# A change to a kernel

A Trainium2 kernel in raw Bass. Each change is traced through the code before it is run; then its result is given, and at the end why.

## The inputs

From the reference program:

~~~python
kernel_name = 'mk_macaron_d2_jaxref_r8_f95d7f'
~~~

The reference program's inputs, by name, type and shape:

~~~text
L0_attn_x: float32 [32, 256, 128]
L0_attn_Wq: float32 [128, 128]
L0_attn_bq: float32 [128]
L0_attn_Wd: float32 [128, 32]
L0_attn_bd: float32 [32]
L0_attn_Wu: float32 [32, 256]
L0_attn_bu: float32 [256]
L0_attn_Wo: float32 [128, 128]
L0_attn_bo: float32 [128]
L0_ffn_weight: float32 [128, 128]
L0_ffn_aux_weight1: float32 [128, 128]
L0_ffn_aux_weight2: float32 [128, 128]
L0_ffn_bias: float32 [128]
L1_attn_Q: float32 [64, 128, 16]
L1_attn_K: float32 [64, 128, 16]
L1_attn_V: float32 [64, 128, 16]
L1_attn_W: float32 [128, 64, 16]
L1_ffn_w_freq_real: float32 [128, 128]
L1_ffn_w_freq_imag: float32 [128, 128]
L1_ffn_bias: float32 [128]
~~~

## The kernel

This version passes the check below. Parts that the changes do not touch are left out, as marked.

~~~python
import concourse.bass as bass
import numpy as np
from concourse import mybir
from contextlib import ExitStack
F32 = mybir.dt.float32
F32R = mybir.dt.float32r
BF16 = mybir.dt.bfloat16
ALU = mybir.AluOpType
ACT = mybir.ActivationFunctionType
AX = mybir.AxisListType
B, T, D = 32, 256, 128
P = 128
TILES = B * T // P
BT = T // P
G = 16
GT = TILES // G
GB = B // G
GW = GT * D
H0, R = 16, 32
E0 = D // H0
H, DQ, DV = 16, 64, 64
PAIRS = H // 2
EPS = 1e-5
Z_EPS = 1e-6
MASKED = -3.0e38
SCORE_SCALE = 1.0 / D
OUT_SCALE = 1.0 / H
LEAD = 5
class Count:
    def __init__(self, i, step=1, base=0):
        self.i, self.step, self.base = i, step, base
    def __add__(self, n):
        return Count(self.i, self.step, self.base + n)
    __radd__ = __add__
    def __sub__(self, n):
        return self + -n
    def __mul__(self, n):
        return Count(self.i, self.step * n, self.base * n)
    __rmul__ = __mul__
def count(n):
    return n.i * n.step + n.base if isinstance(n, Count) else n
def phases(eng, plan, early={}):
    def turn(stages, t):
        for lead, f in stages:
            if 0 <= t + lead < G:
                f(t + lead, (t + lead) % 2)
    last = (G - LEAD) // 2
    before = []
    for stages in plan:
        for t in range(-LEAD, 2):
            if t < 0:
                turn(before, G + t)
            if t in early and not before:
                early[t]()
            turn(stages, t)
        with eng.Fori(1, last) as i:
            for j in range(2):
                for lead, f in stages:
                    f(Count(i, 2, j + lead), (j + lead) % 2)
        for t in range(2 * last, G - LEAD):
            turn(stages, t)
        before = stages
    for t in range(G - LEAD, G):
        turn(before, t)
def batches(eng, batch):
    batch(0, 0, first=True)
    batch(1, 1)
    with eng.Fori(1, B // 2 - 1) as i:
        for j in range(2):
            batch(Count(i, 2, j), j)
    batch(B - 2, 0)
    batch(B - 1, 1, last=True)
def has_batch(b):
    return isinstance(b, Count) or b < B
def above_0(n):
    return isinstance(n, Count) or n > 0
def build(nc, x, Wq, bq, Wd, bd, Wu, bu, Wo, bo, W1, W2, W3, ffn_bias, Q, K, V, W, w_re, w_im, fft_bias, dft, out):
    ctx = ExitStack()
    with ctx:
        def sb(name, shape, dt=F32):
            return ctx.enter_context(nc.sbuf_tensor(name, shape, dt))
        def sem(name):
            return ctx.enter_context(nc.semaphore(name))
        x_all = sb("x_all", [P, TILES * D])
        ident = sb("ident", [P, P])
        mask = sb("mask", [P, T])
        ones_bf = sb("ones_bf", [P, 512], BF16)
        head_mask = sb("head_mask", [P, GB, P])
        wq_s = sb("wq_s", [P, D]); wd_s = sb("wd_s", [P, R]); wu_s = sb("wu_s", [R, 2 * D])
        bd_s = sb("bd_s", [R, 1]); wo_s = sb("wo_s", [P, D])
        w123_s = sb("w123_s", [P, 3, D]); wre_s = sb("wre_s", [P, D]); wim_s = sb("wim_s", [P, D])
        dft_s = sb("dft_s", [P, 3, D])
        rows = sb("rows", [1, 6 * D])
        BQ, FFN_B, FFT_B, BO_B, KV_B = 0, D, 2 * D, 3 * D, 4 * D
        space = sb("space", [P, 2 * BT * H * DV + 2 * PAIRS * T])
        q_raw, k_raw, v_raw = (space[0:DQ, k * D * H:(k + 1) * D * H] for k in range(3))
        w_raw = space[:, 3 * D * H:3 * D * H + DV * H]
        w_heads = space[:, 3 * D * H + DV * H:3 * D * H + 2 * DV * H]
        wt_s = sb("wt_s", [P, 3, D])
        w23 = sb("w23", [P, D]); wc = sb("wc", [P, D])
        wkv = sb("wkv", [P, 2 * D])
        abT = sb("abT", [P, 2, D]); circ = sb("circ", [P, D])
        bias_bf = sb("bias_bf", [P, 6 * D], BF16)
        kvrow = sb("kvrow", [1, 2 * D])
        rest = sb("rest", [1, 2, 4 * D])
        wqk_hi = sb("wqk_hi", [P, 2, H * DQ], F32R); wqk_lo = sb("wqk_lo", [P, 2, H * DQ], F32R)
        v_hi = sb("v_hi", [P, H * DV], F32R); v_lo = sb("v_lo", [P, H * DV], F32R)
        wz = sb("wz", [P, PAIRS, D])
        half_neg = sb("half_neg", [P, GT]); eps_t = sb("eps_t", [P, GT])
        bst = sb("bst", [P, 2, GT, 6]); mv = sb("mv", [P, 2, GT, 2])
        veps = sb("veps", [P, 2, GT]); rstd = sb("rstd", [P, 2, GT]); minus_1 = sb("minus_1", [P, GT])
        neg_mean = sb("neg_mean", [P, 2, GT]); shift = sb("shift", [P, 2, GT])
        act_pause = sb("act_pause", [P, 2])
        pause = sb("pause", [P, 7])
        z_bst = sb("z_bst", [P, BT, 6]); z_mv = sb("z_mv", [P, BT, 2]); z_veps = sb("z_veps", [P, BT])
        z_rstd = sb("z_rstd", [P, BT]); z_xn = sb("z_xn", [P, BT * D]); z_xT = sb("z_xT", [P, T])
        xn = sb("xn", [P, 2, GW])
        xT = sb("xT", [P, 2, GW])
        th = sb("th", [P, 2, GW])
        eq = sb("eq", [P, GW]); ek = sb("ek", [P, GT, P])
        phq = sb("phq", [P, 2, GW]); phk = sb("phk", [P, GT, P])
        vones = sb("vones", [P, GT, P + 1])
        cbd = sb("cbd", [P, GB, P + H0])
        den = sb("den", [P, GT, H0]); zr = sb("zr", [P, GT, H0])
        y0 = sb("y0", [P, GT, P]); yT0 = sb("yT0", [P, GW])
        x_hi = sb("x_hi", [P, 2, T], F32R); x_lo = sb("x_lo", [P, 2, T], F32R)
        qk_hi = sb("qk_hi", [P, 2, 2, T], F32R); qk_lo = sb("qk_lo", [P, 2, 2, T], F32R)
        neg_max = sb("neg_max", [P, 2, 4]); rsum = sb("rsum", [P, 2, 4]); rinv = sb("rinv", [P, 2, 4])
        pr = sb("pr", [P, 2, 2, 3, P])
        pT = sb("pT", [P, 2, 2, 3, P])
        vv = space[:, 0:2 * BT * H * DV].rearrange("p (r t n) -> p r t n", r=2, t=BT)
        yT = space[:, 2 * BT * H * DV:].rearrange("p (r a t) -> p r a t", r=2, a=PAIRS)
        ps = ctx.enter_context(nc.psum_tensor("ps", [P, 8, 512], F32))
        in_x = [sem(f"in_x{k}") for k in range(3)]; in_ffn = sem("in_ffn")
        in_small = sem("in_small"); in_bias = sem("in_bias"); in_qk = sem("in_qk"); in_vw = sem("in_vw")
        pool_const = sem("pool_const");
        su_pe = sem("su_pe"); su_ev = sem("su_ev"); su_row = sem("su_row"); bias_ready = sem("bias_ready")
        su_hi = sem("su_hi"); su_lo = sem("su_lo"); w_heads_ready = sem("w_heads_ready")
        stats_done = sem("stats_done"); mv_ready = sem("mv_ready")
        pool_step = sem("pool_step"); rstd_ready = sem("rstd_ready")
        shift_ready = sem("shift_ready"); neg_mean_ready = sem("neg_mean_ready")
        xn_ready = sem("xn_ready"); xn_act_ready = sem("xn_act_ready"); tr_done = sem("tr_done"); xT_ready = sem("xT_ready")
        mm_done = sem("mm_done"); th_ready = sem("th_ready"); x_ready = sem("x_ready")
        q_done = sem("q_done"); kv_done = sem("kv_done"); ek_ready = sem("ek_ready"); eq_ready = sem("eq_ready"); v0_ready = sem("v0_ready"); phi_ready = sem("phi_ready")
        ctx_done = sem("ctx_done"); cbd_ready = sem("cbd_ready"); nd_done = sem("nd_done")
        den_ready = sem("den_ready"); zr_ready = sem("zr_ready"); y0_ready = sem("y0_ready"); y0t_done = sem("y0t_done"); yT0_ready = sem("yT0_ready")
        qk_done = sem("qk_done"); qkhi_ready = sem("qkhi_ready"); qklo_ready = sem("qklo_ready")
        s_done = sem("s_done"); max_ready = sem("max_ready"); exp_ready = sem("exp_ready")
        rinv_ready = sem("rinv_ready"); pn_ready = sem("pn_ready"); pt_done = sem("pt_done")
        pTa_ready = sem("pTa_ready"); pTb_ready = sem("pTb_ready")
        pv_done = sem("pv_done"); y_ready = sem("y_ready")
        v_done = sem("v_done"); v_ready = sem("v_ready"); w_done = sem("w_done")
        xhi_ready = sem("xhi_ready"); xlo_ready = sem("xlo_ready")
        z_stats_done = sem("z_stats_done"); z_mv_ready = sem("z_mv_ready"); z_veps_ready = sem("z_veps_ready")
        z_rstd_ready = sem("z_rstd_ready"); z_xn_ready = sem("z_xn_ready"); z_tr_done = sem("z_tr_done")
        z_xT_ready = sem("z_xT_ready"); out_ready = sem("out_ready"); out_done = sem("out_done")
        block = ctx.enter_context(nc.Block())
        FFN_LOADS, SMALL_LOADS, BIAS_LOADS = 3, 8, 5
        X_LOADS = (0, 2, 5, G)
        def xg(g, t=0, n=GT):
            return x_all[:, bass.ds(count(g * GW + t * D), n * D)]
        def xb(b, t=0, n=BT):
            return x_all[:, bass.ds(count(b * (BT * D) + t * D), n * D)]
        LIN_Q, LIN_KV, LIN_C, LIN_N, LIN_O = 1, 2, 4, 5, 7
        kv = ps[:, LIN_KV:LIN_KV + 2, :].rearrange("p b (t n) -> p (b t) n", n=2 * P)
        num_den = ps[:, LIN_N:LIN_N + 2, :].rearrange("p b (t n) -> p (b t) n", n=2 * P)
        BANK_OUT = 5
        V_BANKS, W_BANKS = (4, 7), (0, 6)
        BANK_QK, BANK_S, BANK_X, BANK_T = 0, 1, 5, 6
        FIRST_V_BANKS = (BANK_X, BANK_T, BANK_T + 1, BANK_X)
        y_bank = ps[:, BANK_T + 1, 512 - T:512]
        FFN1, LIN, FFN2, SPEC1 = range(4)
        SOFT = 4 * G
        ACT_TILES = {FFN1: 2, LIN: 2, FFN2: 2, SPEC1: 2}
        LN_TURN, W_TURN, ADD_TURN, V_TURN, Z_TURN = 1, 1, 4, 4, 5
        W_STEPS = ((0, 6), (6, 12), (12, 16))
        QK_SCALES = (SCORE_SCALE, 1.0)
        @block.sync
        def _(sp):
            def tiles_of(a, b0, b1):
                return a[b0:b1].rearrange("b (t p) d -> p (b t) d", p=P)
            for k, w in enumerate((W1, W2, W3)):
                sp.dma_start(w123_s[:, k, :], w).then_inc(in_ffn, 16)
            for loaded, g0, g1 in zip(in_x, X_LOADS, X_LOADS[1:]):
                if g0 == X_LOADS[2]:
                    for dst, src in ((bd_s[:], bd.unsqueeze(1)), (wd_s[:], Wd), (wu_s[:], Wu), (wq_s[:], Wq), (wo_s[:], Wo),
                                     (wre_s[:], w_re), (wim_s[:], w_im), (dft_s[:].rearrange("p a d -> p (a d)"), dft)):
                        sp.dma_start(dst, src).then_inc(in_small, 16)
                sp.dma_start(x_all[:, g0 * GW:g1 * GW].rearrange("p (t d) -> p t d", d=D), tiles_of(x, g0 * GB, g1 * GB)).then_inc(loaded, 16)
            sp.dma_start(q_raw, Q.rearrange("q d h -> q (d h)")).then_inc(in_qk, 16)
            sp.dma_start(k_raw, K.rearrange("q d h -> q (d h)")).then_inc(in_qk, 16)
            sp.dma_start(v_raw, V.rearrange("q d h -> q (d h)")).then_inc(in_vw, 16)
            sp.dma_start(w_raw, W.rearrange("d v h -> d (v h)")).then_inc(in_vw, 16)
            with sp.Fori(0, G) as i:
                g = Count(i)
                sp.wait_ge(out_ready, count(GB * g + GB))
                sp.dma_start(out[bass.ds(count(g * GB), GB)].rearrange("b (t p) d -> p (b t) d", p=P),
                             xg(g).rearrange("p (t d) -> p t d", d=D)).then_inc(out_done, 16)
            sp.wait_ge(out_done, 16 * G)
        @block.gpsimd
        def _(pool):
            nc.gpsimd.memset(ident[:], 0.0).then_inc(pool_step, 1)
            nc.gpsimd.memset(mask[:], 0.0).then_inc(pool_step, 1)
            nc.gpsimd.memset(head_mask[:], 1.0).then_inc(pool_step, 1)
            nc.gpsimd.memset(half_neg[:], -0.5)
            nc.gpsimd.memset(eps_t[:], EPS)
            nc.gpsimd.memset(minus_1[:], -1.0)
            nc.gpsimd.memset(ones_bf[:], 1.0)
            nc.gpsimd.memset(vones[:], 1.0)
            pool.wait_ge(pool_step, 3)
            nc.gpsimd.affine_select(out=ident[:], in_=ident[:], compare_op=ALU.not_equal, fill=1.0, base=0,
                                    pattern=[[-1, P]], channel_multiplier=1).then_inc(pool_const, 1)
            nc.gpsimd.affine_select(out=mask[:], in_=mask[:], compare_op=ALU.is_ge, fill=MASKED, base=P,
                                    pattern=[[-1, T]], channel_multiplier=1).then_inc(pool_const, 1)
            hm = head_mask[:].rearrange("p a (h e) -> p (a h) e", e=E0)
            nc.gpsimd.affine_select(out=hm, in_=hm, compare_op=ALU.is_ge, fill=0.0, base=0,
                                    pattern=[[0, GB], [-E0, H0], [0, E0]], channel_multiplier=1).then_inc(pool_step, 1)
            pool.wait_ge(pool_step, 4)
            nc.gpsimd.affine_select(out=hm, in_=hm, compare_op=ALU.is_ge, fill=0.0, base=E0 - 1,
                                    pattern=[[0, GB], [E0, H0], [0, E0]], channel_multiplier=-1).then_inc(pool_const, 1)
            POOL0 = 4
            def inv_std(n, j, w):
                pool.wait_ge(mv_ready, count(n + 1))
                if above_0(n - 1):
                    pool.wait_ge(xn_ready, count(n - 1))
                if w == GT and above_0(n - 1):
                    pool.wait_ge(xn_act_ready, count(n - 1))
                if w == GT:
                    nc.gpsimd.tensor_tensor(neg_mean[:, j, :], mv[:, j, :, 0], minus_1[:], ALU.mult).then_inc(neg_mean_ready, 1)
                nc.gpsimd.tensor_tensor(veps[:, j, 0:w], mv[:, j, 0:w, 1], eps_t[:, 0:w], ALU.add).then_inc(pool_step, 1)
                pool.wait_ge(pool_step, count(n + (POOL0 + 1)))
                nc.gpsimd.tensor_tensor(rstd[:, j, 0:w], veps[:, j, 0:w], half_neg[:, 0:w], ALU.pow).then_inc(rstd_ready, 1)
                if w == GT:
                    pool.wait_ge(rstd_ready, count(n + 1))
                    pool.wait_ge(neg_mean_ready, count(n + 1))
                    nc.gpsimd.tensor_tensor(shift[:, j, :], neg_mean[:, j, :], rstd[:, j, :], ALU.mult).then_inc(shift_ready, 1)
            def g_inv_std(phase):
                return lambda g, j: inv_std(g + phase * G, j, GT)
            phases(pool, [[(5, g_inv_std(phase))] for phase in (FFN1, LIN, FFN2, SPEC1)])
            def scale_probs(n, j):
                pool.wait_ge(rinv_ready, count(n + 1))
                r = rinv[:, j, :].rearrange("p (h q) -> p h q", h=2)
                nc.gpsimd.tensor_tensor(pr[:, j, :, 0, :], pr[:, j, :, 0, :],
                                        r[:, :, 0:1].to_broadcast([P, 2, P]), ALU.mult)
                nc.gpsimd.tensor_tensor(pr[:, j, :, 1:3, :].rearrange("p h b k -> p h (b k)"),
                                        pr[:, j, :, 1:3, :].rearrange("p h b k -> p h (b k)"),
                                        r[:, :, 1:2].to_broadcast([P, 2, 2 * P]), ALU.mult).then_inc(pn_ready, 1)
            pool.wait_ge(in_vw, 32)
            nc.gpsimd.tensor_copy(w_heads.rearrange("d (h v) -> d h v", h=H),
                                  w_raw.rearrange("d (v h) -> d h v", h=H)).then_inc(w_heads_ready, 1)
            def z_inv_std(b):
                pool.wait_ge(z_mv_ready, count(b + 1))
                if above_0(b):
                    pool.wait_ge(z_xn_ready, count(b))
                nc.gpsimd.tensor_tensor(z_veps[:], z_mv[:, :, 1], eps_t[:, 0:BT], ALU.add).then_inc(z_veps_ready, 1)
                pool.wait_ge(z_veps_ready, count(b + 1))
                nc.gpsimd.tensor_tensor(z_rstd[:], z_veps[:], half_neg[:, 0:BT], ALU.pow).then_inc(z_rstd_ready, 1)
            inv_std(SOFT, 0, BT)
            inv_std(SOFT + 1, 1, BT)
            def batch(b, jb, first=False, last=False):
                for p in range(PAIRS):
                    scale_probs(b * PAIRS + p, p % 2)
                    if p == LN_TURN and has_batch(b + 2):
                        inv_std(b + (SOFT + 2), jb, BT)
                    if p == Z_TURN and not first:
                        z_inv_std(b - 1)
            batches(pool, batch)
            z_inv_std(B - 1)
        @block.vector
        def _(dve):
            nc.vector.memset(bias_bf[:], 0.0)
            nc.vector.memset(kvrow[:], 0.0)
            steps = [0]
            def rowstep(ins):
                steps[0] += 1
                ins.then_inc(su_row, 1)
                dve.wait_ge(su_row, count(steps[0]))
            def split(cur, at, n):
                for part in range(3):
                    piece = bias_bf[32 * part:32 * part + 1, at:at + n]
                    rowstep(nc.vector.tensor_copy(piece, cur))
                    if part < 2:
                        nxt = rest[:, part, 0:n]
                        rowstep(nc.vector.tensor_copy(nxt, piece))
                        rowstep(nc.vector.tensor_tensor(nxt, cur, nxt, ALU.subtract))
                        cur = nxt
            def bias_parts():
                dve.wait_ge(in_bias, 16 * BIAS_LOADS)
                nc.vector.tensor_scalar(rows[:, BQ:BQ + D], rows[:, BQ:BQ + D], 1.0, None, ALU.add)
                rowstep(nc.vector.tensor_scalar(rows[:, FFT_B:FFT_B + D], rows[:, FFT_B:FFT_B + D], 0.5, None, ALU.mult))
                split(rows[:, 0:4 * D], 0, 4 * D)
                nc.vector.memset(kvrow[:, 0:1], 0.0).then_inc(bias_ready, 1)
            def bias_of_keys_values():
                dve.wait_ge(su_pe, 5)
                bu_kv = rows[0:1, KV_B:KV_B + 2 * D].rearrange("p (h s e) -> p s h e", s=2, e=E0)
                for s in range(2):
                    rowstep(nc.vector.tensor_tensor(kvrow[:, s * D:(s + 1) * D].rearrange("p (h e) -> p h e", e=E0),
                                                    ps[0:1, 7, s * D:(s + 1) * D].rearrange("p (h e) -> p h e", e=E0),
                                                    bu_kv[:, s], ALU.add))
                rowstep(nc.vector.tensor_scalar(kvrow[:, 0:D], kvrow[:, 0:D], 1.0, None, ALU.add))
                split(kvrow[:], KV_B, 2 * D)
                nc.vector.memset(rest[:, 0, 0:1], 0.0).then_inc(bias_ready, 1)
            def stats(n, xs, w, j, x_at):
                if above_0(x_at):
                    dve.wait_ge(x_ready, count(x_at))
                for t in range(w):
                    last = nc.vector.bn_stats(bst[:, j, t, :], xs(t))
                last.then_inc(stats_done, 1)
                dve.wait_ge(stats_done, count(n + 1))
                nc.vector.memset(pause[:, 4:5], 0.0)
                for t in range(w):
                    last = nc.vector.bn_aggr(mv[:, j, t, :], bst[:, j, t, :])
                last.then_inc(mv_ready, 1)
            def normalise(n, xs, w, j):
                dve.wait_ge(rstd_ready, count(n + 1))
                if above_0(n - 1):
                    dve.wait_ge(tr_done, count(n - 1))
                for t in range(w):
                    last = nc.vector.tensor_scalar(xn[:, j, t * D:(t + 1) * D], xs(t), mv[:, j, t, 0:1],
                                                   rstd[:, j, t:t + 1], ALU.subtract, ALU.mult)
                last.then_inc(xn_ready, 1)
            def g_stats(phase):
                def f(g, j):
                    if phase == FFN1 and isinstance(g, int) and g in X_LOADS:
                        dve.wait_ge(in_x[X_LOADS.index(g)], 16)
                    stats(g + phase * G, lambda t: xg(g, t, 1), GT, j, 0 if phase == FFN1 else g + ((phase - 1) * G + 1))
                return f
            def g_norm(phase):
                return lambda g, j: normalise(g + phase * G, lambda t: xg(g, t, 1), GT - ACT_TILES[phase], j)
            def add_tanh(k):
                def f(g, j):
                    dve.wait_ge(th_ready, count(g + (k * G + 1)))
                    nc.vector.scalar_tensor_tensor(out=xg(g), in0=th[:, j, :], scalar=0.5, in1=xg(g),
                                                   op0=ALU.mult, op1=ALU.add).then_inc(x_ready, 1)
                return f
            def add_bank(done, base, bank):
                def f(g, j):
                    dve.wait_ge(done, count(g + (base + 1)))
                    nc.vector.tensor_tensor(xg(g), ps[:, bank(j), :], xg(g), ALU.add).then_inc(x_ready, 1)
                return f
            def phi_k(g, j):
                dve.wait_ge(v0_ready, count(g + 1))
                if above_0(g):
                    dve.wait_ge(ctx_done, count(g))
                nc.vector.scalar_tensor_tensor(out=phk[:], in0=ek[:], scalar=1.0, in1=kv[:, :, 0:P],
                                               op0=ALU.min, op1=ALU.max).then_inc(phi_ready, 1)
            def phi_q(g, j):
                dve.wait_ge(eq_ready, count(g + 1))
                if above_0(g - 1):
                    dve.wait_ge(nd_done, count(g - 1))
                nc.vector.scalar_tensor_tensor(out=phq[:, j, :], in0=eq[:], scalar=1.0, in1=ps[:, LIN_Q, :],
                                               op0=ALU.min, op1=ALU.max).then_inc(phi_ready, 1)
# ... lines 353 to 371 left out
            phases(dve, [[(3, g_norm(FFN1)), (5, g_stats(FFN1)), (0, add_tanh(0))],
                         [(3, g_norm(LIN)), (0, z_and_y), (5, g_stats(LIN)), (1, phi_k), (1, phi_q), (1, context_mask),
                          (0, add_bank(mm_done, G, lambda j: LIN_O))],
                         [(3, g_norm(FFN2)), (5, g_stats(FFN2)), (0, add_tanh(1))],
                         [(3, g_norm(SPEC1)), (5, g_stats(SPEC1)), (0, add_bank(mm_done, 3 * G, lambda j: BANK_OUT + j))]],
                   early={-2: bias_parts, 1: bias_of_keys_values})
            def ln_soft_stats(b, j):
                stats(b + SOFT, lambda t: xb(b, t, 1), BT, j, 4 * G)
            def ln_soft_norm(b, j):
                normalise(b + SOFT, lambda t: xb(b, t, 1), BT, j)
            def x_low(b, j):
                dve.wait_ge(xhi_ready, count(b + 1))
                nc.vector.tensor_tensor(x_lo[:, j, :], ps[:, BANK_X, 0:T], x_hi[:, j, :].bitcast(F32), ALU.subtract).then_inc(xlo_ready, 1)
            def qk_low(n, j):
                dve.wait_ge(qkhi_ready, count(n + 1))
                if above_0(2 * n - 2):
                    dve.wait_ge(s_done, count(2 * n - 2))
                nc.vector.tensor_tensor(qk_lo[:, j].rearrange("p s k -> p (s k)"), ps[:, BANK_QK, :],
                                        qk_hi[:, j].rearrange("p s k -> p (s k)").bitcast(F32), ALU.subtract).then_inc(qklo_ready, 1)
            def mask_scores(n, j):
                if above_0(2 * n - 2):
                    dve.wait_ge(exp_ready, count(2 * n - 2))
                for h in range(2):
                    dve.wait_ge(s_done, count(2 * n + (1 + h)))
                    nc.vector.memset(pause[:, 2 * j + h:2 * j + h + 1], 0.0)
                    for qt in range(2):
                        w = (qt + 1) * P
                        o = ps[:, BANK_S + 2 * j + h, qt * P:qt * P + w]
                        last = nc.vector.tensor_tensor_reduce(o, o, mask[:, T - w:T], -1.0, -MASKED, ALU.add, ALU.min,
                                                              neg_max[:, j, 2 * h + qt:2 * h + qt + 1])
                    last.then_inc(max_ready, 1)
            def inv_sum(n, j):
                dve.wait_ge(exp_ready, count(2 * n + 2))
                if above_0(n - 1):
                    dve.wait_ge(pn_ready, count(n - 1))
                nc.vector.reciprocal(rinv[:, j, :], rsum[:, j, :]).then_inc(rinv_ready, 1)
            def probs_T(n, j):
                dve.wait_ge(pt_done, count(n + 1))
                if above_0(n - 1):
                    dve.wait_ge(pv_done, count(n - 1))
                nc.vector.tensor_copy(pT[:, j].rearrange("p h b q -> p (h b q)")[:, 0:512],
                                      ps[:, BANK_T, :]).then_inc(pTa_ready, 1)
            def add_z(b):
                dve.wait_ge(w_done, count(b + 1))
                nc.vector.tensor_tensor(xb(b), ps[:, BANK_X, 0:BT * D], xb(b), ALU.add).then_inc(x_ready, 1)
            def add_spectral(b, w_after):
                dve.wait_ge(w_done, count(w_after))
                nc.vector.tensor_tensor(xb(b), ps[:, BANK_X, BT * D:], xb(b), ALU.add).then_inc(out_ready, 1)
# ... lines 420 to 430 left out
            def z_norm(b):
                dve.wait_ge(z_rstd_ready, count(b + 1))
                if above_0(b):
                    dve.wait_ge(z_tr_done, count(b))
                for t in range(BT):
                    last = nc.vector.tensor_scalar(z_xn[:, t * D:(t + 1) * D], xb(b, t, 1), z_mv[:, t, 0:1],
                                                   z_rstd[:, t:t + 1], ALU.subtract, ALU.mult)
                last.then_inc(z_xn_ready, 1)
            def qk_weights_low():
                for i in range(4):
                    dve.wait_ge(su_hi, count(i + 1))
                    at = slice(512 * (i % 2), 512 * (i % 2) + 512)
                    nc.vector.scalar_tensor_tensor(out=wqk_lo[:, i // 2, at], in0=ps[:, i, :], scalar=QK_SCALES[i // 2],
                                                   in1=wqk_hi[:, i // 2, at].bitcast(F32),
                                                   op0=ALU.mult, op1=ALU.subtract).then_inc(su_lo, 1)
            def v_low():
                for i in range(2):
                    dve.wait_ge(su_hi, count(4 + i + 1))
                    nc.vector.tensor_tensor(v_lo[:, 512 * i:512 * i + 512], ps[:, V_BANKS[i], :],
                                            v_hi[:, 512 * i:512 * i + 512].bitcast(F32), ALU.subtract).then_inc(su_lo, 1)
            ln_soft_stats(0, 0)
            ln_soft_norm(0, 0)
            ln_soft_stats(1, 1)
            qk_weights_low()
            x_low(0, 0)
            v_low()
            ln_soft_norm(1, 1)
            qk_low(0, 0)
            qk_low(1, 1)
            mask_scores(0, 0)
            qk_low(2, 0)
            mask_scores(1, 1)
            def batch(b, jb, first=False, last=False):
                for p in range(PAIRS):
                    n, j = b * PAIRS + p, p % 2
                    if not (first and p == 0):
                        probs_T(n - 1, 1 - j)
                    inv_sum(n, j)
                    if p == LN_TURN and not last:
                        x_low(b + 1, 1 - jb)
                    if p == LN_TURN and has_batch(b + 2):
                        ln_soft_stats(b + 2, jb)
                    if p == LN_TURN + 2 and has_batch(b + 2):
                        ln_soft_norm(b + 2, jb)
                    if p == ADD_TURN and not first:
                        add_z(b - 1)
                        if above_0(b - 1):
                            add_spectral(b - 2, b)
                    if p == Z_TURN and not first:
                        z_stats(b - 1)
                    if p == Z_TURN + 1 and not first:
                        z_norm(b - 1)
                    if not (last and p >= PAIRS - 3):
                        qk_low(n + 3, 1 - j)
                    if not (last and p >= PAIRS - 2):
                        mask_scores(n + 2, j)
            batches(dve, batch)
            probs_T(B * PAIRS - 1, 1)
            add_z(B - 1)
            add_spectral(B - 2, B)
            z_stats(B - 1)
            z_norm(B - 1)
            add_spectral(B - 1, B + 1)
        @block.scalar
        def _(act):
            for done, dst, src in ((in_bias, rows[:, FFN_B:FFN_B + D], ffn_bias.unsqueeze(0)), (in_bias, rows[:, BQ:BQ + D], bq.unsqueeze(0)),
                                   (in_bias, rows[:, FFT_B:FFT_B + D], fft_bias.unsqueeze(0)),
                                   (in_bias, rows[:, BO_B:BO_B + D], bo.unsqueeze(0)), (in_bias, rows[:, KV_B:KV_B + 2 * D], bu.unsqueeze(0))):
                act.dma_start(dst, src).then_inc(done, 16)
            act.wait_ge(su_pe, 1)
            nc.scalar.copy(wt_s[:, 0:2, :].rearrange("p a d -> p (a d)"), ps[:, 0, 0:2 * D]).then_inc(su_ev, 1)
            act.wait_ge(su_pe, 2)
            nc.scalar.copy(w23[:], ps[:, 2, 0:D]).then_inc(su_ev, 1)
            act.wait_ge(su_pe, 3)
            nc.scalar.copy(wc[:], ps[:, 3, 0:D]).then_inc(su_ev, 1)
            def small_out():
                act.wait_ge(su_pe, 4)
                nc.scalar.copy(wt_s[0:R, 2, :], ps[0:R, 2, 0:D])
                nc.scalar.copy(abT[:, 0, :], ps[:, 3, 0:D])
                nc.scalar.mul(abT[:, 1, :], ps[:, 3, D:2 * D], -1.0).then_inc(su_ev, 1)
                act.wait_ge(su_pe, 5)
                nc.scalar.copy(wkv[:], ps[:, 4, 0:2 * D])
                nc.scalar.mul(circ[:], ps[:, 2, D:2 * D], 0.5 / D).then_inc(su_ev, 1)
            def qk_weights_high():
                for i in range(4):
                    act.wait_ge(su_pe, count(6 + i))
                    nc.scalar.mul(wqk_hi[:, i // 2, 512 * (i % 2):512 * (i % 2) + 512], ps[:, i, :], QK_SCALES[i // 2]).then_inc(su_hi, 1)
            def v_high():
                for i in range(2):
                    act.wait_ge(su_pe, count(10 + i))
                    nc.scalar.copy(v_hi[:, 512 * i:512 * i + 512], ps[:, V_BANKS[i], :]).then_inc(su_hi, 1)
            def w_out():
                for i in range(2):
                    act.wait_ge(su_pe, count(12 + i))
                    nc.scalar.mul(wz[:, 4 * i:4 * i + 4, :].rearrange("p h d -> p (h d)"), ps[:, W_BANKS[i], :], OUT_SCALE).then_inc(su_ev, 1)
            def act_norm(phase):
                def f(g, j):
                    n = g + phase * G
                    act.wait_ge(shift_ready, count(n + 1))
                    if above_0(n - 1):
                        act.wait_ge(tr_done, count(n - 1))
                    nc.scalar.copy(act_pause[:, j:j + 1], shift[:, j, 0:1])
                    for t in range(GT - ACT_TILES[phase], GT):
                        last = nc.scalar.activation(xn[:, j, t * D:(t + 1) * D], xg(g, t, 1), ACT.Identity,
                                                    bias=shift[:, j, t:t + 1], scale=rstd[:, j, t:t + 1])
                    last.then_inc(xn_act_ready, 1)
                return f
            def xT_out(phase):
                def f(g, j):
                    act.wait_ge(tr_done, count(g + (phase * G + 1)))
                    if phase == LIN and (isinstance(g, Count) or g >= 2):
                        act.wait_ge(q_done, count(g - 1))
                        act.wait_ge(kv_done, count(g - 1))
                    else:
                        if above_0(g + (phase * G - 1)):
                            act.wait_ge(mm_done, count(g + (phase * G - 1)))
                    nc.scalar.copy(xT[:, j, :], ps[:, 0 if phase == LIN else j, :]).then_inc(xT_ready, 1)
                return f
            def tanh(phase, k):
                def f(g, j):
                    act.wait_ge(mm_done, count(g + (phase * G + 1)))
                    if above_0(g + (phase * G - 1)):
                        act.wait_ge(x_ready, count(g + (phase * G - 1)))
                    nc.scalar.activation(th[:, j, :], ps[:, BANK_OUT + j, :], ACT.Tanh).then_inc(th_ready, 1)
                return f
            def exp_k(g, j):
                act.wait_ge(kv_done, count(g + 1))
                if above_0(2 * g - 1):
                    act.wait_ge(phi_ready, count(2 * g - 1))
                nc.scalar.activation(ek[:], kv[:, :, 0:P], ACT.Exp, bias=-1.0).then_inc(ek_ready, 1)
            def values_lin(g, j):
                if above_0(g):
                    act.wait_ge(ctx_done, count(g))
                nc.scalar.copy(vones[:, :, 0:P], kv[:, :, P:2 * P]).then_inc(v0_ready, 1)
            def exp_q(g, j):
                act.wait_ge(q_done, count(g + 1))
                if above_0(2 * g):
                    act.wait_ge(phi_ready, count(2 * g))
                nc.scalar.activation(eq[:], ps[:, LIN_Q, :], ACT.Exp, bias=-1.0).then_inc(eq_ready, 1)
            def y0T_out(g, j):
                act.wait_ge(y0t_done, count(g + 1))
                act.wait_ge(mm_done, count(g + G))
                nc.scalar.copy(yT0[:], ps[:, LIN_C, :]).then_inc(yT0_ready, 1)
# ... lines 574 to 578 left out
            def x_high(b, j):
                act.wait_ge(tr_done, count(b + (SOFT + 1)))
                if above_0(2 * PAIRS * (b - 1)):
                    act.wait_ge(s_done, count(2 * PAIRS * (b - 1)))
                nc.scalar.copy(x_hi[:, j, :], ps[:, BANK_X, 0:T]).then_inc(xhi_ready, 1)
            def qk_high(n, j):
                act.wait_ge(qk_done, count(n + 1))
                if above_0(2 * n - 2):
                    act.wait_ge(s_done, count(2 * n - 2))
                nc.scalar.copy(qk_hi[:, j].rearrange("p s k -> p (s k)"), ps[:, BANK_QK, :]).then_inc(qkhi_ready, 1)
# ... lines 589 to 602 left out
            def probs_T(n, j):
                act.wait_ge(pt_done, count(n + 1))
                if above_0(n - 1):
                    act.wait_ge(pv_done, count(n - 1))
                nc.scalar.copy(pT[:, j].rearrange("p h b q -> p (h b q)")[:, 512:768], ps[:, BANK_T + 1, 0:256]).then_inc(pTb_ready, 1)
            def values_out(b, j, c, bank=BANK_X):
                act.wait_ge(v_done, count(4 * b + (c + 1)))
                if c == 0:
                    if above_0(PAIRS * (b - 1)):
                        act.wait_ge(pv_done, count(PAIRS * (b - 1)))
                nc.scalar.copy(vv[:, j, c % 2, 512 * (c // 2):512 * (c // 2) + 512], ps[:, bank, :]).then_inc(v_ready, 1)
            def y_out(b, jb, p):
                act.wait_ge(pv_done, count(b * PAIRS + (p + 1)))
                if p == 0:
                    if above_0(b - 1):
                        act.wait_ge(w_done, count(b - 1))
                nc.scalar.copy(yT[:, jb, p, :], y_bank).then_inc(y_ready, 1)
            def z_xT_out(b):
                act.wait_ge(z_tr_done, count(b + 1))
                if above_0(b):
                    act.wait_ge(w_done, count(b + 1))
                nc.scalar.copy(z_xT[:], ps[:, BANK_X, T:2 * T]).then_inc(z_xT_ready, 1)
            qk_weights_high()
            x_high(0, 0)
            v_high()
            w_out()
            qk_high(0, 0)
            for c in range(2):
                values_out(0, 0, c, FIRST_V_BANKS[c])
            qk_high(1, 1)
            values_out(0, 0, 2, FIRST_V_BANKS[2])
            qk_high(2, 0)
            exp_head(0, 0, 0)
            exp_head(0, 0, 1)
            values_out(0, 0, 3, FIRST_V_BANKS[3])
            def batch(b, jb, first=False, last=False):
                for p in range(PAIRS):
                    n, j = b * PAIRS + p, p % 2
                    if not (first and p == 0):
                        probs_T(n - 1, 1 - j)
                    if not (last and p >= PAIRS - 3):
                        qk_high(n + 3, 1 - j)
                    if not (last and p >= PAIRS - 1):
                        exp_head(n + 1, 1 - j, 0)
                    if p > 0:
                        y_out(b, jb, p - 1)
                    elif not first:
                        y_out(b - 1, 1 - jb, PAIRS - 1)
                    if not (last and p >= PAIRS - 1):
                        exp_head(n + 1, 1 - j, 1)
                    if p == 0 and above_0(b - 1):
                        z_xT_out(b - 2)
                    if p == 0 and not last:
                        x_high(b + 1, 1 - jb)
                    if p >= V_TURN and not last:
                        values_out(b + 1, 1 - jb, p - V_TURN)
            batches(act, batch)
            probs_T(B * PAIRS - 1, 1)
            y_out(B - 1, 1, PAIRS - 1)
            z_xT_out(B - 2)
            z_xT_out(B - 1)
        @block.tensor
        def _(pe):
            mm, tr = nc.tensor.matmul, nc.tensor.transpose
            wu_kv = wu_s[:].rearrange("r (h s e) -> r s h e", s=2, e=E0)
            pe.wait_ge(pool_const, 3)
            pe.wait_ge(in_ffn, 16 * FFN_LOADS)
            tr(ps[:, 0, 0:D], w123_s[:, 0, :], ident[:])
            tr(ps[:, 0, D:2 * D], w123_s[:, 1, :], ident[:]).then_inc(su_pe, 1)
            pe.wait_ge(su_ev, 1)
            mm(ps[:, 2, 0:D], wt_s[:, 1, :], w123_s[:, 2, :], start=True, stop=True).then_inc(su_pe, 1)
            pe.wait_ge(su_ev, 2)
            mm(ps[:, 3, 0:D], wt_s[:, 0, :], w23[:], start=True, stop=True).then_inc(su_pe, 1)
            pe.wait_ge(su_ev, 3)
            def small_products():
                pe.wait_ge(in_small, 16 * SMALL_LOADS)
                tr(ps[0:R, 2, 0:D], wd_s[:], ident[:])
                cos, sin, nsin = (dft_s[:, k, :] for k in range(3))
                mm(ps[:, 3, 0:D], wre_s[:], cos, start=True, stop=False, skip_group_check=True)
                mm(ps[:, 3, 0:D], wim_s[:], sin, start=False, stop=True, skip_group_check=True)
                mm(ps[:, 3, D:2 * D], wim_s[:], cos, start=True, stop=False, skip_group_check=True)
                mm(ps[:, 3, D:2 * D], wre_s[:], nsin, start=False, stop=True, skip_group_check=True).then_inc(su_pe, 1)
                pe.wait_ge(su_ev, 4)
                for s in range(2):
                    mm(ps[:, 4, s * D:(s + 1) * D], wt_s[0:R, 2, :], wu_kv[:, s], start=True, stop=True)
                for s in range(2):
                    mm(ps[0:1, 7, s * D:(s + 1) * D], bd_s[:], wu_kv[:, s], start=True, stop=True)
                mm(ps[:, 2, D:2 * D], abT[:, 0, :], cos, start=True, stop=False, skip_group_check=True)
                mm(ps[:, 2, D:2 * D], abT[:, 1, :], sin, start=False, stop=True, skip_group_check=True).then_inc(su_pe, 1)
            def qk_weights():
                pe.wait_ge(in_qk, 32)
                for i in range(4):
                    raw = (q_raw, k_raw)[i // 2].rearrange("q (d h) -> q h d", h=H)
                    for h in range(H // 2):
                        last = tr(ps[:, i, h * DQ:(h + 1) * DQ], raw[:, (i % 2) * (H // 2) + h, :], ident[0:DQ, 0:DQ])
                    last.then_inc(su_pe, 1)
            def v_weights():
                pe.wait_ge(in_vw, 32)
                v_h = v_raw.rearrange("v (d h) -> v h d", h=H)
                for h in range(H):
                    last = tr(ps[:, V_BANKS[h // 8], (h % 8) * DV:(h % 8 + 1) * DV], v_h[:, h, :], ident[0:DV, 0:DV])
                    if h % 8 == 7:
                        last.then_inc(su_pe, 1)
            def out_weights():
                pe.wait_ge(w_heads_ready, 1)
                pe.wait_ge(su_lo, 1)
                for p in range(PAIRS):
                    last = tr(ps[:, W_BANKS[p // 4], (p % 4) * D:(p % 4 + 1) * D], w_heads[:, p * P:(p + 1) * P], ident[:])
                    if p % 4 == 3:
                        last.then_inc(su_pe, 1)
            def transpose(phase):
                def f(g, j):
                    n = g + phase * G
                    pe.wait_ge(xn_ready, count(g + (phase * G + 1)))
                    pe.wait_ge(xn_act_ready, count(n + 1))
                    if phase == LIN or isinstance(g, int) and g == 0:
                        if above_0(n):
                            pe.wait_ge(xT_ready, count(n))
                    elif above_0(n - 1):
                        pe.wait_ge(xT_ready, count(n - 1))
                    if phase == FFN2 and isinstance(g, int) and g == 1:
                        pe.wait_ge(phi_ready, 2 * G)
                    for t in range(GT):
                        last = tr(ps[:, 0 if phase == LIN else j, t * P:(t + 1) * P], xn[:, j, t * D:(t + 1) * D], ident[:])
                    last.then_inc(tr_done, 1)
                return f
            def bias_rows(at, n):
                return bias_bf[:, at:at + n].unsqueeze(1).to_broadcast([P, 512 // n, n])
            def product(phase, w, bias, freed, before):
                def f(g, j):
                    pe.wait_ge(xT_ready, count(g + (phase * G + 1)))
                    if phase == FFN1 and isinstance(g, int) and g == 0:
                        pe.wait_ge(bias_ready, 1)
                    if phase == FFN2 and isinstance(g, int) and g == 0:
                        pe.wait_ge(y0_ready, G)
                    if above_0(g + (before - 1)):
                        pe.wait_ge(freed, count(g + (before - 1)))
                    bank = ps[:, BANK_OUT + j, :]
                    mm(bank.rearrange("p (t d) -> p t d", d=D), ones_bf[:, 0:P], bias_rows(bias, D), start=True, stop=False,
                       skip_group_check=True)
                    for t in range(GT):
                        last = mm(bank[:, t * D:(t + 1) * D], xT[:, j, t * P:(t + 1) * P], w, start=False, stop=True,
                                  skip_group_check=True)
                    last.then_inc(mm_done, 1)
# ... lines 747 to 763 left out
            def queries(g, j):
                if above_0(2 * g):
                    pe.wait_ge(phi_ready, count(2 * g))
                mm(ps[:, LIN_Q, :], bias_bf[:, BQ:BQ + D], ones_bf[:], start=True, stop=False, skip_group_check=True)
                mm(ps[:, LIN_Q, :], wq_s[:], xT[:, j, :], start=False, stop=True, skip_group_check=True).then_inc(q_done, 1)
# ... lines 769 to 788 left out
            def y0_transpose(g, j):
                pe.wait_ge(y0_ready, count(g + 1))
                for t in range(GT):
                    last = tr(ps[:, LIN_C, t * P:(t + 1) * P], y0[:, t, :], ident[:])
                last.then_inc(y0t_done, 1)
# ... lines 794 to 808 left out
            def x_transpose(b, j):
                pe.wait_ge(xn_ready, count(b + (SOFT + 1)))
                for t in range(BT):
                    last = tr(ps[:, BANK_X, t * P:(t + 1) * P], xn[:, j, t * D:(t + 1) * D], ident[:])
                last.then_inc(tr_done, 1)
# ... lines 814 to 834 left out
            def probs_transpose(n, j):
                pe.wait_ge(pn_ready, count(n + 1))
                if above_0(n):
                    pe.wait_ge(pTa_ready, count(n))
                for k in range(6):
                    if k == 4 and above_0(n):
                        pe.wait_ge(pTb_ready, count(n))
                        pe.wait_ge(y_ready, count(n))
                    last = tr(ps[:, BANK_T + k // 4, (k % 4) * P:(k % 4 + 1) * P], pr[:, j, k // 3, k % 3, :], ident[:])
                last.then_inc(pt_done, 1)
            def values(b, j, c, bank=BANK_X):
                at = slice(512 * (c // 2), 512 * (c // 2) + 512)
                tok = slice((c % 2) * P, (c % 2 + 1) * P)
                mm(ps[:, bank, :], x_hi[:, j, tok], v_hi[:, at], start=True, stop=False, skip_group_check=True)
                mm(ps[:, bank, :], x_hi[:, j, tok], v_lo[:, at], start=False, stop=False, skip_group_check=True)
                mm(ps[:, bank, :], x_lo[:, j, tok], v_hi[:, at], start=False, stop=True, skip_group_check=True).then_inc(v_done, 1)
            def products(n, p, jb, j):
                pe.wait_ge(pTa_ready, count(n + 1))
                pe.wait_ge(pTb_ready, count(n + 1))
                for kt in range(BT):
                    for k in range(2):
                        h = 2 * p + k
                        last = mm(y_bank[k * DV:(k + 1) * DV, kt * P:T], vv[:, jb, kt, h * DV:(h + 1) * DV],
                                  pT[:, j, k, 0:2, :] if kt == 0 else pT[:, j, k, 2, :], start=(kt == 0), stop=(kt == 1),
                                  skip_group_check=True)
                last.then_inc(pv_done, 1)
# ... lines 861 to 868 left out
            def spectral_transpose(b):
                pe.wait_ge(z_xn_ready, count(b + 1))
                for t in range(BT):
                    last = tr(ps[:, BANK_X, T + t * P:T + (t + 1) * P], z_xn[:, t * D:(t + 1) * D], ident[:])
                last.then_inc(z_tr_done, 1)
# ... lines 874 to 888 left out
            pe.wait_ge(su_ev, 6)
            qk_product(0, 0, 0, 0)
            pe.wait_ge(su_lo, 6)
            values(0, 0, 0)
            pe.wait_ge(su_ev, 7)
            values(0, 0, 1, FIRST_V_BANKS[1])
            pe.wait_ge(qklo_ready, 1)
            qk_product(1, 1, 0, 1)
            scores(0, 0, 0)
            values(0, 0, 2, FIRST_V_BANKS[2])
            pe.wait_ge(qklo_ready, 2)
            qk_product(2, 2, 0, 0)
            scores(1, 0, 1)
            pe.wait_ge(v_ready, 1)
            values(0, 0, 3)
            pe.wait_ge(v_ready, 3)
            def batch(b, jb, first=False, last=False):
                for p in range(PAIRS):
                    n, j = b * PAIRS + p, p % 2
                    if not (last and p >= PAIRS - 3):
                        pe.wait_ge(qklo_ready, count(n + 3))
                        qk_product(n + 3, (p + 3) % PAIRS, jb if p + 3 < PAIRS else 1 - jb, 1 - j)
                    if not (last and p >= PAIRS - 2):
                        scores(n + 2, jb if p + 2 < PAIRS else 1 - jb, j)
                    if p > 0:
                        products(n - 1, p - 1, jb, 1 - j)
                    elif not first:
                        products(n - 1, PAIRS - 1, 1 - jb, 1 - j)
                    if p == 0:
                        pe.wait_ge(v_ready, count(4 * (b + 1)))
                        if not last:
                            x_transpose(b + 1, 1 - jb)
                        if above_0(b - 1):
                            spectral_transpose(b - 2)
                    if p == W_TURN and not first:
                        if not last:
                            pe.wait_ge(xlo_ready, count(b + 2))
                        if above_0(b - 1):
                            pe.wait_ge(z_xT_ready, count(b - 1))
                    if W_TURN <= p < W_TURN + len(W_STEPS) and not first:
                        project_out(b - 1, 1 - jb, W_STEPS[p - W_TURN])
                    if p == W_TURN + len(W_STEPS) - 1 and above_0(b - 1):
                        spectral_product(b - 2)
                    if p == V_TURN and not last:
                        pe.wait_ge(xlo_ready, count(b + 2))
                        if not first:
                            pe.wait_ge(x_ready, count(b + SOFT))
                        if above_0(b - 1):
                            pe.wait_ge(out_ready, count(b - 1))
                    if p > V_TURN and not last:
                        pe.wait_ge(v_ready, count(4 * (b + 1) + (p - V_TURN)))
                    if p >= V_TURN and not last:
                        values(b + 1, 1 - jb, p - V_TURN)
                    probs_transpose(n, j)
            batches(pe, batch)
            products(B * PAIRS - 1, PAIRS - 1, 1, 1)
            pe.wait_ge(out_ready, B - 2)
            spectral_transpose(B - 2)
            pe.wait_ge(z_xT_ready, B - 1)
            project_out(B - 1, 1, (0, BT * PAIRS))
            spectral_product(B - 2)
            pe.wait_ge(out_ready, B - 1)
            spectral_transpose(B - 1)
            pe.wait_ge(z_xT_ready, B)
            spectral_product(B - 1)
_INS = ["L0_attn_x", "L0_attn_Wq", "L0_attn_bq", "L0_attn_Wd", "L0_attn_bd", "L0_attn_Wu", "L0_attn_bu",
        "L0_attn_Wo", "L0_attn_bo", "L0_ffn_weight", "L0_ffn_aux_weight1", "L0_ffn_aux_weight2", "L0_ffn_bias",
        "L1_attn_Q", "L1_attn_K", "L1_attn_V", "L1_attn_W", "L1_ffn_w_freq_real", "L1_ffn_w_freq_imag", "L1_ffn_bias"]
def dft_tables():
    a = 2 * np.pi / D * (np.arange(D)[:, None] * np.arange(D)[None, :] % D)
    return np.concatenate([np.cos(a), np.sin(a), -np.sin(a)], axis=1).astype(np.float32)
def kernel(**inputs):
    import concourse.bacc as bacc
    from concourse.bass_utils import run_bass_kernel_spmd
    nc = bacc.Bacc("TRN2", target_bir_lowering=False, num_devices=1)
    arrays, args = {}, []
    for name in _INS:
        a = np.ascontiguousarray(inputs[name])
        arrays[name] = a
        args.append(nc.dram_tensor(name, a.shape, mybir.dt.from_np(a.dtype), kind="ExternalInput").ap())
    arrays["dft"] = dft_tables()
    args.append(nc.dram_tensor("dft", (D, 3 * D), F32, kind="ExternalInput").ap())
    args.append(nc.dram_tensor("out", (B, T, D), F32, kind="ExternalOutput").ap())
    build(nc, *args)
    r = run_bass_kernel_spmd(nc, [arrays], core_ids=[0])
    return r.results[0]["out"]
~~~

## The check

Each version is built for the chip and then run in the instruction-level simulator with its race detector on. The run must end, and the outputs must be finite and agree with the reference within bounds. A version can fail by a data race, a semaphore race, a deadlock, NaN or inf, wrong values, a read of memory that it has not written, or a refusal by the build. The simulator fills memory that was never written with NaN and refuses most reads of bytes that still belong to an earlier tile.

## Change 1, to the kernel above

~~~diff
--- before.py
+++ after.py
@@ -47,13 +47,13 @@
     last = (G - LEAD) // 2
     before = []
     for stages in plan:
-        for t in range(-LEAD, 2):
+        for t in range(-LEAD, 4):
             if t < 0:
                 turn(before, G + t)
             if t in early and not before:
                 early[t]()
             turn(stages, t)
-        with eng.Fori(1, last) as i:
+        with eng.Fori(2, last) as i:
             for j in range(2):
                 for lead, f in stages:
                     f(Count(i, 2, j + lead), (j + lead) % 2)
@@ -62,10 +62,10 @@
         before = stages
     for t in range(G - LEAD, G):
         turn(before, t)
-def batches(eng, batch):
+def batches(eng, batch, loop):
     batch(0, 0, first=True)
     batch(1, 1)
-    with eng.Fori(1, B // 2 - 1) as i:
+    with loop(1, B // 2 - 1) as i:
         for j in range(2):
             batch(Count(i, 2, j), j)
     batch(B - 2, 0)
@@ -131,7 +131,7 @@
         vv = space[:, 0:2 * BT * H * DV].rearrange("p (r t n) -> p r t n", r=2, t=BT)
         yT = space[:, 2 * BT * H * DV:].rearrange("p (r a t) -> p r a t", r=2, a=PAIRS)
         ps = ctx.enter_context(nc.psum_tensor("ps", [P, 8, 512], F32))
-        in_x = [sem(f"in_x{k}") for k in range(3)]; in_ffn = sem("in_ffn")
+        in_x = [sem(f"in_x{k}") for k in range(6)]; in_ffn = sem("in_ffn")
         in_small = sem("in_small"); in_bias = sem("in_bias"); in_qk = sem("in_qk"); in_vw = sem("in_vw")
         pool_const = sem("pool_const");
         su_pe = sem("su_pe"); su_ev = sem("su_ev"); su_row = sem("su_row"); bias_ready = sem("bias_ready")
@@ -156,7 +156,7 @@
         z_xT_ready = sem("z_xT_ready"); out_ready = sem("out_ready"); out_done = sem("out_done")
         block = ctx.enter_context(nc.Block())
         FFN_LOADS, SMALL_LOADS, BIAS_LOADS = 3, 8, 5
-        X_LOADS = (0, 2, 5, G)
+        X_LOADS = (0, 1, 2, 4, 6, 8, G)
         def xg(g, t=0, n=GT):
             return x_all[:, bass.ds(count(g * GW + t * D), n * D)]
         def xb(b, t=0, n=BT):
@@ -182,7 +182,7 @@
             for k, w in enumerate((W1, W2, W3)):
                 sp.dma_start(w123_s[:, k, :], w).then_inc(in_ffn, 16)
             for loaded, g0, g1 in zip(in_x, X_LOADS, X_LOADS[1:]):
-                if g0 == X_LOADS[2]:
+                if g0 == X_LOADS[4]:
                     for dst, src in ((bd_s[:], bd.unsqueeze(1)), (wd_s[:], Wd), (wu_s[:], Wu), (wq_s[:], Wq), (wo_s[:], Wo),
                                      (wre_s[:], w_re), (wim_s[:], w_im), (dft_s[:].rearrange("p a d -> p (a d)"), dft)):
                         sp.dma_start(dst, src).then_inc(in_small, 16)
@@ -264,7 +264,7 @@
                         inv_std(b + (SOFT + 2), jb, BT)
                     if p == Z_TURN and not first:
                         z_inv_std(b - 1)
-            batches(pool, batch)
+            batches(pool, batch, pool.Fori)
             z_inv_std(B - 1)
         @block.vector
         def _(dve):
@@ -484,7 +484,7 @@
                         qk_low(n + 3, 1 - j)
                     if not (last and p >= PAIRS - 2):
                         mask_scores(n + 2, j)
-            batches(dve, batch)
+            batches(dve, batch, lambda start, end: nc.Fori(start, end, engines=[dve.engine], head_slot={dve.engine: 0}))
             probs_T(B * PAIRS - 1, 1)
             add_z(B - 1)
             add_spectral(B - 2, B)
@@ -656,7 +656,7 @@
                         x_high(b + 1, 1 - jb)
                     if p >= V_TURN and not last:
                         values_out(b + 1, 1 - jb, p - V_TURN)
-            batches(act, batch)
+            batches(act, batch, act.Fori)
             probs_T(B * PAIRS - 1, 1)
             y_out(B - 1, 1, PAIRS - 1)
             z_xT_out(B - 2)
@@ -940,7 +940,7 @@
                     if p >= V_TURN and not last:
                         values(b + 1, 1 - jb, p - V_TURN)
                     probs_transpose(n, j)
-            batches(pe, batch)
+            batches(pe, batch, pe.Fori)
             products(B * PAIRS - 1, PAIRS - 1, 1, 1)
             pe.wait_ge(out_ready, B - 2)
             spectral_transpose(B - 2)
~~~

### Trace

1. The diff, hunk by hunk.
- `phases`: the unrolled prologue becomes `range(-LEAD, 4)` and the loop `Fori(2, last)`; touches the group index `g`, the slot `j` and every semaphore count of all four phases on the engines that call `phases`.
- `batches` takes a `loop` argument; same bounds `(1, B // 2 - 1)`.
- `in_x` grows from 3 to 6 semaphores.
- `X_LOADS = (0, 1, 2, 4, 6, 8, G)`: six loads of `x_all`.
- The eight `in_small` loads move to `g0 == X_LOADS[4]`, which is 6.
- Pool, ScalarE and TensorE pass their own `Fori` as `loop`.
- VectorE passes `nc.Fori(start, end, engines=[dve.engine], head_slot={dve.engine: 0})`.

2. Constants: `TILES = 64`, `G = 16`, `GT = 4`, `GB = 2`, `GW = 512`, `last = (16 - 5) // 2 = 5`. Does the new split still visit each turn once? Before: prologue t = -5..1, loop i = 1..4 giving t = 2i + j = 2..9, tail `range(10, 11)` giving t = 10, and t = 11..15 through `turn(before, G + t)` in the next phase or the final loop. After: prologue t = -5..3, loop i = 2, 3, 4 giving t = 4,5 / 6,7 / 8,9, tail t = 10, then 11..15 as before. The sequence -5..15 has no gap and no repeat, so each engine issues the same stages in the same order and every increment count is unchanged.

3. Turns t = 2, 3 now reach the stage functions as ints. Does any function emit differently for an int than for a `Count`? Slots: `turn` gives `(t + lead) % 2`, the loop gave `(j + lead) % 2`; with t = 2 + j these agree. The bound `0 <= t + lead < G` holds, since g runs from 2 to at most 3 + 5 = 8. `above_0` returns True for a `Count` and `n > 0` for an int. In the printed stages the smallest arguments at g = 2 are `g - 1 = 1` (`phi_q`, `tanh` in FFN1, `product` with `before` 0), `n - 1 >= 1`, `2 * g - 1 = 3`; all are above 0, so no wait is dropped. `xT_out` tests `isinstance(g, Count) or g >= 2`, true for g >= 2. The special cases `g == 0` and `g == 1` in `transpose` and `product` are not reached by g >= 2. In `g_stats` for later phases `x_at = g + (phase - 1) * G + 1` is positive. The waits emitted match the old loop trip i = 1.

4. `early={-2: bias_parts, 1: bias_of_keys_values}` fires under `t in early and not before`; keys -2 and 1 are both still inside `range(-5, 4)`, each once, in the first phase. The `phases` calls of ScalarE and TensorE and the bodies of `context_mask`, `z_and_y`, `keys_values`, `lin_context`, `lin_outputs` and `lin_project_out` are left out; their early keys and int tests cannot be read.

5. The loads. `zip(in_x, X_LOADS, X_LOADS[1:])` has lengths 6, 7, 6 and gives six DMAs: groups [0,1), [1,2), [2,4), [4,6), [6,8), [8,16), each with its own semaphore, incremented once by 16. Shapes for the first: destination `x_all[:, 0:512]` as [128, 4, 128]; source `tiles_of(x, 0, 2)` is 2 batches × 2 tiles = [128, 4, 128]. For the last: columns 4096..8192 give 32 tiles, batches 16..32 give 32 tiles. The union covers all 8192 columns once. The Trainium skill, DMA: Bandwidth & Descriptors, warns that two DMAs in flight on one semaphore can fill each other's count; here no `in_x[k]` has a second incrementer, so a wait for 16 has one meaning.

6. Does each chunk get its wait? The line is `if phase == FFN1 and isinstance(g, int) and g in X_LOADS: dve.wait_ge(in_x[X_LOADS.index(g)], 16)`. `g_stats(FFN1)` has lead 5, so the prologue gives int g = t + 5 = 0..8. Then g = 0 waits `in_x[0]` (t = -5), g = 1 `in_x[1]`, g = 2 `in_x[2]`, g = 4 `in_x[3]`, g = 6 `in_x[4]` (t = 1), g = 8 `in_x[5]` (t = 3). The chunk at 8 is the suspect: under the old prologue g = 8 would be a `Count` and the wait skipped. The bound 4 makes t = 3 an int turn, which closes it. Groups 3, 5, 7 lie in chunks already waited for, and 9..14 (loop) and 15 (t = 10) lie in the chunk of `in_x[5]`. `g = 16` would index `in_x[6]`, but `t + lead < G` excludes it.

7. Other first readers of `x_all`. `normalise` for group g waits `rstd_ready >= n + 1`; Pool increments it after `pool.wait_ge(mv_ready, count(n + 1))`, and `mv_ready` follows `stats` of that group, which stands behind the `in_x` wait. `act_norm` waits `shift_ready >= n + 1`, on the same chain. `add_tanh` writes `xg(g)` after `th_ready`, five turns behind the stats. No DMA write of `x_all` meets an unordered access.

8. The small loads. `X_LOADS[4] = 6` is among the g0 values 0, 1, 2, 4, 6, 8, so the branch fires exactly once and `in_small` reaches 8 × 16 = 128, the value in `pe.wait_ge(in_small, 16 * SMALL_LOADS)`. Can the move close a cycle? The sync block has no wait before its final `Fori`; all loads are issued unconditionally. VectorE at t = 1 runs `bias_of_keys_values` (waits `su_pe >= 5`, which needs `in_small`) and then waits `in_x[4]`; both DMAs arrive whatever the compute engines do. The `in_qk` and `in_vw` loads into `space` keep their place after the x loads.

9. Space and semaphores. No SBUF or PSUM tensor changes. The named semaphores rise from about 71 to 74, against the 256 on the core, of which some are reserved (the 256 per NeuronCore is from the Trainium skill, Trainium Architecture — The Big Picture). The longer prologue adds two turns of instructions per phase and no loop.

10. The `loop` argument. `pool.Fori`, `act.Fori` and `pe.Fori` are the same bound methods that `eng.Fori` named; trips i = 1..14 give batches 2,3 up to 28,29, and 0, 1, 30, 31 stay unrolled. For VectorE the lambda receives `(1, 15)` and hands the same bounds to `nc.Fori`, restricted to `dve.engine`. The body, its waits and increments are untouched: i = 1, j = 0, p = 0 gives n = 16, `inv_sum` waits `exp_ready >= 34`, as before. What `head_slot` does and whether the builder takes it, the Trainium skill does not say; this is the one open point, and it names no buffer, bank or semaphore.

11. Weighing. Steps 2 and 3 show the same stages and waits, step 8 no cycle, step 9 no shortage. No fault was found in the printed lines. The residual risks, in order: a build refusal of the new `nc.Fori` arguments, then an int test in a left-out stage. The riskiest new access is `bn_stats` reading `xg(8)` from the last chunk, closed by `dve.wait_ge(in_x[X_LOADS.index(g)], 16)` at t = 3 of `range(-LEAD, 4)`. The version is expected to pass.

Verdict before the run: it passes the check (chance of passing: 85 in 100).

### Result

The version passed the check. It also gave the right result on a Trainium2 chip.

## Why change 1 passed

A near version failed with a data race:

~~~text
RaceCondition: Single-core race (core 0)
READ(x_all) without proper synchronization with prior op WRITE(x_all) that updates in_x4 to 16, but this READ only waited on in_x4 >= 0.
Prior Instruction I-67 :  SP DMACopy out=[dt.float32@x_all_set+3584:[[8192, 128], [128, 16], [1, 128]]] in=[dt.float32@L0_attn_x_set+458752:[[512, 32], [16384, 16], [1, 512]]] queue=qSPDynamicHW mode=Copy oob_is_err=True cce_op=AluOpType.bypass single_packet=False dst_dge_shape=(262144, 4, 512, 16, 1048576, 32, 0, 1) ant_dge_precooked=False  update:S[in_x4]+=16
Current Instruction I-1031 : DVE BNStats out=[dt.float32@bst_set+24:[[48, 128], [1, 6]]] in=[dt.float32@x_all_set:R[DVE_tmp_1036][[8192, 128], [1, 128]]] 
~~~

From that version to this one:

~~~diff
--- before.py
+++ after.py
@@ -48,5 +48,5 @@
     before = []
     for stages in plan:
-        for t in range(-LEAD, 2):
+        for t in range(-LEAD, 4):
             if t < 0:
                 turn(before, G + t)
@@ -54,5 +54,5 @@
                 early[t]()
             turn(stages, t)
-        with eng.Fori(1, last) as i:
+        with eng.Fori(2, last) as i:
             for j in range(2):
                 for lead, f in stages:
@@ -157,5 +157,5 @@
         block = ctx.enter_context(nc.Block())
         FFN_LOADS, SMALL_LOADS, BIAS_LOADS = 3, 8, 5
-        X_LOADS = (0, 1, 2, 4, 7, 11, G)
+        X_LOADS = (0, 1, 2, 4, 6, 8, G)
         def xg(g, t=0, n=GT):
             return x_all[:, bass.ds(count(g * GW + t * D), n * D)]
~~~

The fragile place is the wait for the six `x_all` loads. It stands only under `if phase == FFN1 and isinstance(g, int) and g in X_LOADS`, so a chunk is waited for only if its first group is reached in an unrolled turn; inside `Fori`, `g` is a `Count` and no wait is emitted. This rule comes from the code. `g_stats(FFN1)` has lead 5, so `range(-LEAD, 4)` gives int groups 0..8, which covers every chunk start in `(0, 1, 2, 4, 6, 8, G)`.

The near version had `range(-LEAD, 2)`, int groups 0..6, and starts at 7 and 11. I-67 is the `in_x4` load: offset 3584 = 7 × 512, 16 tiles, groups 7..10. I-1031 reads through a register address, so from the loop, and writes `bst` at +24, slot 1: likely group 7 on the first trip. The message shows that it waited only for `in_x4 >= 0`. The Trainium skill, DMA: Bandwidth & Descriptors, states that only the full completion count means the data has landed, so waits on earlier chunks do not cover it.

All three hunks are needed: the longer prologue alone leaves 11 unwaited, the new starts alone leave 8 (neither run). The kernel before the change was safe because 0, 2 and 5 lie in 0..6.

The trace in hindsight. Step 6 decided it: group 8 is an int at t = 3 and waits on `in_x[5]`, the same mechanism that the near version lacked.

Two statements are false. Step 9, "from about 71 to 74": the count is 70 to 73. Step 3, "The waits emitted match the old loop trip i = 1": `g_stats` now adds the `in_x[5]` wait at g = 8. Step 11 repeats this error in "the same stages and waits".

Steps 3, 4 and 7 rested partly on left-out stage bodies and `phases` calls. The result settles both doubts of step 11: the build took `head_slot`, and no int test in a left-out stage broke the run.

To carry over. When a wait is emitted only for unrolled (int) loop indices, and a change moves load boundaries or the prologue length, list the indices that the waiting stage sees as ints, lead included, and check that every chunk start is among them.
